# A change to a kernel

A Trainium2 kernel in Tile. Each change is traced through the code before it is run; then its result is given, and at the end why.

## The inputs

From the reference program:

~~~python
kernel_name = 'mk_flamingo_gated_d1_seqx_r4_d9c9ec'
~~~

The reference program's inputs, by name, type and shape:

~~~text
x: float32 [4, 512, 512]
ctx_1024: float32 [4, 512, 256]
g_xattn: float32 [1]
g_ffn: float32 [1]
L0_xattn_Wq: float32 [128, 256]
L0_xattn_bq: float32 [128]
L0_xattn_Wk: float32 [128, 256]
L0_xattn_bk: float32 [128]
L0_ffn_Wr: float32 [64, 512]
L0_ffn_router_bias: float32 [64]
L0_ffn_affinity: float32 [64, 4]
L0_ffn_te_W1: float32 [256, 512]
L0_ffn_te_b1: float32 [256]
L0_ffn_te_W2: float32 [4, 256]
L0_ffn_te_b2: float32 [4]
L0_ffn_Wg: float32 [64, 512, 128]
L0_ffn_Wu: float32 [64, 512, 128]
L0_ffn_Wd: float32 [64, 128, 512]
L0_ffn_Sg: float32 [2, 512, 512]
L0_ffn_Su: float32 [2, 512, 512]
L0_ffn_Sd: float32 [2, 512, 512]
~~~

## The kernel

This version passes the check below.

~~~python
from contextlib import ExitStack
import concourse.bass as bass
import concourse.tile as tile
from concourse import mybir
from concourse.bass import ds, ts
from concourse.masks import make_identity, make_upper_triangular
from concourse._compat import with_exitstack
F32 = mybir.dt.float32
F32R = mybir.dt.float32r
F16 = mybir.dt.float16
I32 = mybir.dt.int32
U32 = mybir.dt.uint32
AF = mybir.ActivationFunctionType
ALU = mybir.AluOpType
AX = mybir.AxisListType
PSUM = bass.MemoryType.PSUM
DRAM = bass.MemoryType.DRAM
P = 128
B, L, C = 4, 512, 512
CC = C // P
CX = 256
D = 128
E, K, F = 64, 4, 128
NT = B * L // P
TB = L // P
NSH, H = 2, 512
HC = NSH * H // P
HG = 2
HT = 256
ND = 4
GU = CC * 2 * F
R2 = 25
NT1 = E + R2
NOV = B * L * K // P - 1
NJ = NT1 + NOV
NOV1 = 8
S_SCORES = 5.0
S_RANKS = 2.0
S_PLACES = 5.0
S_TABLE = 12.0
S_FIRST = 7.0
S_NEXT = 2.6
S_LAST = 40.0
NA = 1
LN_EPS = 1e-5
@with_exitstack
def flamingo_kernel(
    ctx: ExitStack,
    tc: tile.TileContext,
    x, ctxT, g_xattn, g_ffn, WqT, bq, WkT, bk,
    WrT, router_bias, affT, te_W1T, te_b1, te_W2T, te_b2,
    Wexp,
    out,
):
    nc = tc.nc
    xf = x.rearrange("b t c -> (b t) c")
    of = out.rearrange("b t c -> (b t) c")
    const = ctx.enter_context(tc.tile_pool(name="const", bufs=1))
    keep = ctx.enter_context(tc.tile_pool(name="keep", bufs=1))
    small = ctx.enter_context(tc.tile_pool(name="small", bufs=3))
    dram = ctx.enter_context(tc.tile_pool(name="dram", bufs=1, space=DRAM))
    xn2_dram = dram.tile([B * L + P, C + K], F32, name="xn2_dram")
    accs = [dram.tile([B * L + P, C], F32, name=f"acc{i}") for i in range(NA)]
    ps = ctx.enter_context(tc.tile_pool(name="ps", bufs=1, space=PSUM))
    def bank(tag="mm"):
        return ps.tile([P, 512], F32, tag=tag, name=tag, bufs=3)
    def mm3(o, a, b, start, stop):
        nc.tensor.matmul(o, lhsT=a[0], rhs=b[1], start=start, stop=False)
        nc.tensor.matmul(o, lhsT=a[0], rhs=b[0], start=False, stop=False)
        nc.tensor.matmul(o, lhsT=a[1], rhs=b[0], start=False, stop=stop)
    def split(dst, src, sub=None):
        nc.scalar.copy(dst[0], src)
        (sub or nc.vector).tensor_sub(dst[1], src, dst[0].bitcast(F32))
    spare = ctx.enter_context(tc.tile_pool(name="spare", bufs=1))
    route = ctx.enter_context(ExitStack())
    rpool = route.enter_context(tc.tile_pool(name="route", bufs=1, side="right"))
    apair = ctx.enter_context(tc.tile_pool(name="apair", bufs=2))
    wraw = ctx.enter_context(tc.tile_pool(name="wraw", bufs=2))
    attn = ctx.enter_context(ExitStack())
    acon = attn.enter_context(tc.tile_pool(name="acon", bufs=1))
    early = ctx.enter_context(ExitStack())
    hpool = early.enter_context(tc.tile_pool(name="early", bufs=1, side="right"))
    apool = attn.enter_context(tc.tile_pool(name="attn", bufs=1))
    xs = [keep.tile([P, TB, C], F32, tag=f"x{b}", name=f"x_{b}") for b in range(B)]
    ctx_t = []
    def load_x(b):
        for t in range(TB):
            nc.sync.dma_start(xs[b][:, t, :], xf[ts(b * TB + t, P), :])
    def load_ctx(b):
        c_t = hpool.tile([P, 2, L], F32, tag="ctx", name=f"ctx_{b}")
        if b:
            nc.sync.dma_start(c_t, ctxT[b].rearrange("(c p) n -> p c n", p=P))
        else:
            for c in range(2):
                nc.sync.dma_start(c_t[:, c, :], ctxT[b, ts(c, P), :])
        ctx_t.append(c_t)
    wqk = hpool.tile([P, 2, 2, D], F32, tag="A", name="wqk", bufs=4)
    nc.sync.dma_start(wqk[:, 0], WqT.rearrange("(c p) d -> p c d", p=P))
    nc.sync.dma_start(wqk[:, 1], WkT.rearrange("(c p) d -> p c d", p=P))
    load_ctx(0)
    load_x(0)
    bqk = hpool.tile([P, 2], F32, name="bqk")
    nc.sync.dma_start(bqk[:, 0:1], bq.rearrange("(d o) -> d o", o=1))
    nc.sync.dma_start(bqk[:, 1:2], bk.rearrange("(d o) -> d o", o=1))
    gates = const.tile([P, 2], F32, name="gates")
    nc.sync.dma_start(gates[:, 0:1], g_xattn.rearrange("(o d) -> o d", o=1).broadcast_to([P, 1]))
    nc.sync.dma_start(gates[:, 1:2], g_ffn.rearrange("(o d) -> o d", o=1).broadcast_to([P, 1]))
    load_ctx(1)
    load_x(1)
    load_x(2)
    load_x(3)
    ident = const.tile([P, P], F32, name="ident")
    make_identity(nc, ident)
    ones = const.tile([P, P], F32, name="ones")
    nc.gpsimd.memset(ones, 1.0)
    onesh = const.tile([P, P], F16, name="onesh")
    nc.gpsimd.memset(onesh, 1.0)
    tri = const.tile([P, P], F32, name="tri")
    make_upper_triangular(nc, tri, diag=False)
    before = const.tile([P, P], F16, name="before")
    nc.gpsimd.tensor_copy(before, tri)
    identh = const.tile([P, P], F16, name="identh")
    nc.gpsimd.tensor_copy(identh, ident)
    twice = const.tile([E, 2, E], F16, name="twice")
    for i in range(2):
        nc.gpsimd.tensor_copy(twice[:, i], ident[:E, :E])
    eps = const.tile([P, 1], F32, name="eps")
    nc.gpsimd.memset(eps, LN_EPS)
    first = const.tile([P, 1], F32, name="first")
    nc.scalar.activation(first, ones[:, 0:1], AF.Sqrt)
    def iota(name, shape, pattern, cm, dt=F32, base=0):
        i = const.tile(shape, I32, name=name + "_i")
        nc.gpsimd.iota(i, pattern=pattern, base=base, channel_multiplier=cm)
        f = const.tile(shape, dt, name=name)
        nc.gpsimd.tensor_copy(f, i)
        return f
    row = iota("row", [P, NJ], [[1, NJ]], 0, F16)
    part = iota("part", [P, 1], [[1, 1]], 1)
    tok = iota("tok", [P, NT], [[P, NT]], 1, base=1)
    void = iota("void", [P, 1], [[1, 1]], 1, base=B * L + 1)
    fulls = iota("fulls", [P, NT - 1], [[P, NT - 1]], 0, base=P)
    gap = iota("gap", [P, E], [[-1, E]], 0, base=E - 1)
    gapc = iota("gapc", [P, 1], [[1, 1]], -1, base=E - 1)
    wr_f = acon.tile([P, CC, E], F32, name="wr_f")
    nc.sync.dma_start(wr_f, WrT.rearrange("(c p) e -> p c e", p=P))
    rb = rpool.tile([P, E], F32, name="rb")
    nc.sync.dma_start(rb, router_bias.rearrange("(o e) -> o e", o=1).broadcast_to([P, E]))
    aff = rpool.tile([ND, E], F32, name="aff")
    nc.sync.dma_start(aff, affT)
    w1 = acon.tile([P, CC, HT], F32, name="w1")
    nc.sync.dma_start(w1, te_W1T.rearrange("(c p) f -> p c f", p=P))
    b1 = rpool.tile([P, HT // P], F32, name="b1")
    nc.sync.dma_start(b1, te_b1.rearrange("(c p) -> p c", p=P), allow_slow_non_contiguous=True)
    w2 = rpool.tile([P, HT // P, ND], F32, name="w2")
    nc.sync.dma_start(w2, te_W2T.rearrange("(c p) d -> p c d", p=P))
    b2 = rpool.tile([1, ND], F32, name="b2")
    nc.sync.dma_start(b2, te_b2.rearrange("(o d) -> o d", o=1))
    wqk2 = [hpool.tile([P, 2, 2, D], F32R, name=f"wqk{i}") for i in "hl"]
    split(wqk2, wqk)
    wr = [acon.tile([P, CC, 2, E], F32R, name=f"wr{i}") for i in "hl"]
    def split_router():
        for i in range(2):
            split([w[:, :, i, :] for w in wr], wr_f)
    def transposed(src, dst):
        pt = ps.tile([P, CC * P], F32, tag="tr", name="tr", bufs=2)
        for c in range(CC):
            nc.tensor.transpose(pt[:, ts(c, P)], src[:, ts(c, P)], ident)
        split(dst, pt.rearrange("p (c t) -> p c t", c=CC))
    mv1 = acon.tile([P, NT, 2], F32, name="mv1")
    r1 = acon.tile([P, NT], F32, name="r1")
    nm1 = acon.tile([P, NT], F32, name="nm1")
    def stats(b):
        for t in range(TB):
            st = small.tile([P, 6], F32, tag="bnst", name="bnst")
            nc.vector.bn_stats(st, xs[b][:, t, :])
            nc.vector.bn_aggr(mv1[:, b * TB + t, :], st)
    def rsqrt(out, v, scale, n):
        w, h, q = (
            small.tile([P, n], d, tag=f"rs{i}{n}", name=f"rs{i}", bufs=1) for i, d in enumerate([F32, I32, F32])
        )
        nc.vector.tensor_scalar(w, v, scale, LN_EPS, ALU.mult, ALU.add)
        nc.vector.tensor_single_scalar(h, w.bitcast(I32), 1, op=ALU.arith_shift_right)
        nc.vector.tensor_scalar(h, h, -1.0, float(0x5F3759DF), ALU.mult, ALU.add)
        y = h.bitcast(F32)
        for i in range(3):
            nc.vector.tensor_mul(q, y, y)
            nc.vector.scalar_tensor_tensor(q, q, -0.5, w, ALU.mult, ALU.mult)
            nc.vector.scalar_tensor_tensor(out, q, 1.5, y, ALU.add, ALU.mult)
            y = out
    def rstd(lo, hi):
        if lo:
            rsqrt(r1[:, lo:hi], mv1[:, lo:hi, 1], 1.0, hi - lo)
        else:
            nc.scalar.activation(r1[:, lo:hi], mv1[:, lo:hi, 1], AF.Sqrt, bias=eps)
            nc.vector.reciprocal(r1[:, lo:hi], r1[:, lo:hi])
        nc.vector.scalar_tensor_tensor(
            nm1[:, lo:hi], mv1[:, lo:hi, 0], -1.0, r1[:, lo:hi], ALU.mult, ALU.mult
        )
    xT = [[keep.tile([P, CC, L], F32R, tag=f"xT{b}{i}", name=f"xT_{b}{i}") for i in "hl"] for b in range(B)]
    xmT = rpool.tile([P, CC, B], F32, name="xmT")
    tg = const.tile([P, 2], F32, name="tg")
    ATs = {}
    def heads(b):
        cs = [v[:, 0:2, :] for v in xT[b]]
        if b:
            split(cs, ctx_t[b], nc.gpsimd)
        else:
            for c in range(2):
                split([v[:, c, :] for v in cs], ctx_t[b][:, c, :])
        qk = []
        for i in range(2):
            pq = bank()
            for c in range(2):
                mm3(pq, [w[:, i, c, :] for w in wqk2], [v[:, c, :] for v in cs], c == 0, c == 1)
            d = [hpool.tile([P, L], F32R, tag=f"qk{i}{j}", name=f"qk{i}{j}") for j in "hl"]
            nc.scalar.activation(d[0], pq, AF.Identity, bias=bqk[:, i : i + 1])
            nc.vector.scalar_tensor_tensor(
                d[1], pq, bqk[:, i : i + 1], d[0].bitcast(F32), ALU.add, ALU.subtract
            )
            qk.append(d)
        if 0 < b < B - 1:
            load_ctx(b + 1)
        return qk
    def normed(b):
        for t in range(TB):
            xn = hpool.tile([P, C], F32, tag="xn", name="xn", bufs=3)
            i = b * TB + t
            if b:
                nc.scalar.activation(
                    xn, xs[b][:, t, :], AF.Identity, bias=nm1[:, i : i + 1], scale=r1[:, i : i + 1]
                )
            else:
                nc.vector.tensor_scalar(
                    xn, xs[b][:, t, :], mv1[:, i, 0:1], r1[:, i : i + 1], ALU.subtract, ALU.mult
                )
            transposed(xn, [v[:, :, ts(t, P)] for v in xT[b]])
    def softmax(b, qk):
        ATs[b] = [apair.tile([P, CC, C], F32R, tag=f"AT{i}", name=f"AT{i}") for i in "hl"]
        As = []
        for m in range(CC):
            pe = bank()
            mm3(pe, [v[:, ts(m, P)] for v in qk[0]], qk[1], True, True)
            nmax = small.tile([P, 1], F32, tag="nmax", name="nmax")
            nc.vector.tensor_reduce(nmax, pe, AX.X, ALU.max, negate=True)
            A = hpool.tile([P, C], F32, tag="A", name="A", bufs=4)
            z = small.tile([P, 1], F32, tag="z", name="z")
            nc.scalar.activation(A, pe, AF.Exp, bias=nmax, accum_out=z)
            rz = small.tile([P, 1], F32, tag="rz", name="rz")
            nc.vector.reciprocal(rz, z)
            nc.vector.tensor_mul(rz, rz, tg[:, 0:1])
            if b or m % 2:
                nc.gpsimd.tensor_mul(A, A, rz.to_broadcast([P, C]))
            else:
                nc.vector.tensor_scalar(A, A, rz, None, ALU.mult)
            As.append(A)
        return As
    def turned(b, m, A):
        transposed(A, [v[:, :, ts(m, P)] for v in ATs[b]])
    mids = {}
    def attended(b, t):
        if t == 0:
            mids[b] = [small.tile([P, TB], F32, tag=f"mid{i}", name=f"mid{i}", bufs=2) for i in range(3)]
        sm, sq, nm = mids[b]
        px = bank("sh")
        for c in range(CC):
            mm3(px, [v[:, c, ts(t, P)] for v in xT[b]], [v[:, c, :] for v in ATs[b]], c == 0, c == CC - 1)
        xt = xs[b][:, t, :]
        nc.vector.scalar_tensor_tensor(xt, px, 1.0, xt, ALU.mult, ALU.add, accum_out=sm[:, t : t + 1])
        nc.vector.tensor_scalar(nm[:, t : t + 1], sm[:, t : t + 1], -1.0 / C, None, ALU.mult)
        junk = apool.tile([P, C], F32, tag="xn2", name="junk", bufs=3)
        nc.scalar.activation(junk, xt, AF.Square, bias=nm[:, t : t + 1], accum_out=sq[:, t : t + 1])
        if b == B - 1:
            scaled(b, t, t + 1)
        elif t == TB - 1:
            scaled(b, 0, TB)
    def scaled(b, lo, hi):
        _, sq, nm = mids[b]
        rsqrt(sq[:, lo:hi], sq[:, lo:hi], 1.0 / C, hi - lo)
        nc.vector.tensor_mul(nm[:, lo:hi], nm[:, lo:hi], sq[:, lo:hi])
    xsums = {}
    def renormed(b, t):
        _, r2, nm = mids[b]
        xn = apool.tile([P, C], F32, tag="xn2", name="xn2", bufs=3)
        nc.scalar.activation(
            xn, xs[b][:, t, :], AF.Identity, bias=nm[:, t : t + 1], scale=r2[:, t : t + 1]
        )
        nc.sync.dma_start(xn2_dram[ts(b * TB + t, P), :C], xn)
        transposed(xn, [v[:, :, ts(t, P)] for v in xT[b]])
        if t == 0:
            xsums[b] = [xn]
        elif t == 1:
            xsum = apool.tile([P, C], F32, tag="xsum", name="xsum")
            nc.gpsimd.tensor_add(xsum, xsums[b][0], xn)
            xsums[b] = [xsum]
        elif t == 2:
            nc.gpsimd.tensor_add(xsums[b][0], xsums[b][0], xn)
        elif b < B - 1:
            nc.gpsimd.tensor_add(xsums[b][0], xsums[b][0], xn)
        else:
            xsums[b].append(xn)
    def mean(b):
        pm = bank()
        for c in range(CC):
            for i, rows in enumerate(xsums[b]):
                nc.tensor.matmul(
                    pm[:, c : c + 1], lhsT=rows[:, ts(c, P)], rhs=ones[:, 0:1], start=i == 0,
                    stop=i == len(xsums[b]) - 1,
                )
        nc.vector.tensor_scalar(xmT[:, :, b : b + 1], pm[:, :CC].unsqueeze(2), 1.0 / L, None, ALU.mult)
    raws, n_raw = [wraw], [0]
    def next_raw(cols=slice(0, GU + C)):
        raw = raws[n_raw[0] % len(raws)].tile([P, GU + C], F32, tag="raw", name="raw")
        n_raw[0] += 1
        return raw[:, cols]
    def load_weights(idx):
        raw = next_raw()
        nc.gpsimd.indirect_dma_start(
            out=raw, out_offset=None, in_=Wexp,
            in_offset=bass.IndirectOffsetOnAxis(ap=idx, axis=0),
        )
        return raw
    def split_weights(gu, dn, raw):
        split(gu, raw[:, :GU])
        split(dn, raw[:, GU:])
    shw, shraw = [], {}
    gu_cols, dn_cols = slice(0, GU), slice(GU, GU + C)
    def shared_load(g, i, cols):
        shraw[i] = next_raw(cols)
        nc.sync.dma_start(shraw[i], Wexp[ts(E + g * HG + i, P), cols])
    def shared_split(i, cols):
        split([v[:, cols] for v in shw[i]], shraw[i])
    def shared_weights():
        for i in range(HG):
            shw.append([apair.tile([P, CC * C], F32R, tag=f"AT{j}", name=f"shw{j}") for j in "hl"])
            for cols in (gu_cols, dn_cols):
                shared_load(0, i, cols)
                shared_split(i, cols)
    def cleared():
        zero = acon.tile([P, C + K], F32, name="zero")
        nc.vector.memset(zero, 0.0)
        nc.sync.dma_start(xn2_dram[ds(B * L, P), :], zero)
        for a in accs:
            for i in range(NT + 1):
                nc.sync.dma_start(a[ts(i, P), :], zero[:, :C])
    def encoded(lo, hi):
        nb = hi - lo
        h1 = small.tile([P, HT // P, nb], F32, tag="h1", name="h1", bufs=1)
        pb = bank()
        p1 = [pb[:, ts(f, nb)] for f in range(HT // P)]
        p2, p3, p4 = pb[:nb, ds(16, ND)], pb[:ND, ds(24, nb)], pb[:, ds(E, nb * E)]
        for f in range(HT // P):
            for c in range(CC):
                nc.tensor.matmul(
                    p1[f], lhsT=w1[:, c, ts(f, P)], rhs=xmT[:, c, lo:hi], start=c == 0, stop=c == CC - 1
                )
        for f in range(HT // P):
            nc.scalar.activation(h1[:, f, :], p1[f], AF.Gelu, bias=b1[:, f : f + 1])
        for f in range(HT // P):
            nc.tensor.matmul(p2, lhsT=h1[:, f, :], rhs=w2[:, f, :], start=f == 0, stop=False)
        nc.tensor.matmul(p2, lhsT=ones[0:1, :nb], rhs=b2, start=False, stop=True)
        tmax = small.tile([nb, 1], F32, tag="tmax", name="tmax", bufs=1)
        nc.vector.tensor_reduce(tmax, p2, AX.X, ALU.max, negate=True)
        td = small.tile([nb, ND], F32, tag="td", name="td", bufs=1)
        tz = small.tile([nb, 1], F32, tag="tz", name="tz", bufs=1)
        nc.scalar.activation(td, p2, AF.Exp, bias=tmax, accum_out=tz)
        nc.vector.reciprocal(tz, tz)
        nc.vector.tensor_scalar(td, td, tz, 0.5, ALU.mult, ALU.mult)
        nc.tensor.transpose(p3, td, ident[:nb, :nb])
        tdT = rtmp.tile([ND, nb, P], F32, tag="tdT", name="tdT")
        nc.vector.tensor_copy(tdT, p3.unsqueeze(2).to_broadcast([ND, nb, P]))
        for b in range(nb):
            nc.tensor.matmul(p4[:, ts(b, E)], lhsT=tdT[:, b, :], rhs=aff, start=True, stop=True)
        return p4.rearrange("p (b e) -> p b e", b=nb)
    cums = {}
    eb = [P, TB, K, E]
    ohs = {}
    def logits(b):
        pl = bank()
        for c in range(CC):
            mm3(pl, [w[:, c].rearrange("p i e -> p (i e)") for w in wr], [v[:, c, :] for v in xT[b]],
                c == 0, c == CC - 1)
        lT = rtmp.tile([E, L], F32, tag="junk", name="lT", bufs=2)
        nc.scalar.copy(lT, pl[:E])
        plt = bank()
        for t in range(TB):
            nc.tensor.transpose(plt[:, ts(t, E)], lT[:, ts(t, P)], ident[:E, :E])
        nc.scalar.copy(lg[:, ts(b, TB), :], plt[:, : TB * E].rearrange("p (t e) -> p t e", t=TB))
    def scored(b, dom):
        tb = ts(b, TB)
        l = lg[:, tb, :]
        nc.vector.tensor_add(l, l, dom.to_broadcast([P, TB, E]))
        nc.gpsimd.tensor_add(sels[:, tb, :], l, rb.unsqueeze(1).to_broadcast([P, TB, E]))
    def marked(o, v):
        shape = [o.shape[0], o.shape[1], o.shape[2] // 2, 2]
        nc.vector.tensor_tensor(
            o.rearrange("p i (n u) -> p i n u", u=2),
            row[:, : o.shape[2]].rearrange("p (n u) -> p n u", u=2).unsqueeze(1).to_broadcast(shape),
            v.unsqueeze(2).to_broadcast(shape), ALU.is_equal,
        )
    def chosen(b):
        tb = ts(b, TB)
        sel = sels[:, tb, :]
        m8 = small.tile([P, TB, 8], F32, tag="m8", name="m8")
        i8 = small.tile([P, TB, 8], U32, tag="i8", name="i8")
        for t in range(TB):
            nc.vector.max(m8[:, t, :], sel[:, t, :])
            nc.vector.max_index(i8[:, t, :], m8[:, t, :], sel[:, t, :])
        idx = small.tile([P, TB, K, 2], F16, tag="idx", name="idx")
        nc.vector.tensor_copy(idx, i8[:, :, :K].unsqueeze(3).to_broadcast([P, TB, K, 2]))
        ohb = ohs[b] = rtmp.tile(eb, F16, tag="oh", name="oh", bufs=4)
        marked(ohb.rearrange("p t k e -> p (t k) e"), idx.rearrange("p t k i -> p (t k) i"))
    def ranked(b):
        tb = ts(b, TB)
        ohb = ohs[b]
        pr = bank()
        prv = pr[:, : TB * E].rearrange("p (t e) -> p t e", t=TB)
        for k in range(K):
            nc.tensor.matmul(prv, lhsT=before, rhs=ohb[:, :, k, :], start=k == 0, stop=False)
        if b:
            nc.tensor.matmul(
                prv, lhsT=onesh[0:1, :], rhs=cums[b - 1].unsqueeze(1).to_broadcast([1, TB, E]),
                start=False, stop=False,
            )
        for t in range(TB - 1):
            m = TB - 1 - t
            for k in range(K):
                nc.tensor.matmul(
                    prv[:, t + 1 :], lhsT=onesh,
                    rhs=ohb[:, t, k, :].unsqueeze(1).to_broadcast([P, m, E]), start=False,
                    stop=t == TB - 2 and k == K - 1,
                )
        pq = ps.tile([P, TB * 2 * P], F16, tag="mm", name="mmh", bufs=3)
        for i in range(TB * 2):
            nc.tensor.transpose(pq[:, ts(i, P)], ohb[:, i // 2, ds(i % 2 * 2, 2), :].rearrange("p k e -> p (k e)"), identh)
        nc.scalar.copy(ohT[:, b], pq)
        rank = rtmp.tile([P, TB, E], F16, tag="rank", name="rank", bufs=2)
        nc.scalar.copy(rank, prv)
        pc = bank()
        for t in range(TB):
            for k in range(K):
                nc.tensor.matmul(
                    pc[:1, :E], lhsT=onesh[:, 0:1], rhs=ohb[:, t, k, :], start=t == 0 and k == 0,
                    stop=t == TB - 1 and k == K - 1 and b == 0,
                )
        if b:
            nc.tensor.matmul(pc[:1, :E], lhsT=onesh[0:1, 0:1], rhs=cums[b - 1], start=False, stop=True)
        cums[b] = small.tile([1, E], F16, tag="cum", name="cum", bufs=2)
        nc.vector.tensor_copy(cums[b], pc[:1, :E])
        junk2 = rtmp.tile(eb, F16, tag="junk", name="junk2", bufs=2)
        nc.vector.tensor_tensor(junk2, ohb, rank.unsqueeze(2).to_broadcast(eb), ALU.mult)
        nc.vector.reduce_sum(rk[:, tb, :], junk2, AX.X)
        nc.vector.tensor_copy(rki[:, tb, :], rk[:, tb, :])
        nc.vector.tensor_single_scalar(qi[:, tb, :], rki[:, tb, :], 7, op=ALU.arith_shift_right)
        nc.vector.tensor_single_scalar(ri[:, tb, :], rki[:, tb, :], P - 1, op=ALU.bitwise_and)
        nc.vector.tensor_copy(qf[:, tb, :], qi[:, tb, :])
        nc.vector.tensor_copy(rh[:, tb], ri[:, tb, :].unsqueeze(3).to_broadcast([P, TB, K, 2]))
    late_sums = []
    def sums():
        while late_sums:
            nc.vector.reduce_sum(*late_sums.pop(), AX.X)
    def exps():
        lmax = rtmp.tile([P, NT], F32, name="lmax")
        nc.vector.tensor_reduce(lmax, lg, AX.X, ALU.max, negate=True)
        for i in range(NT):
            nc.scalar.activation(
                lg[:, i, :], lg[:, i, :], AF.Exp, bias=lmax[:, i : i + 1], accum_out=zs[:, i : i + 1]
            )
    def probed(b, i):
        half = [P, TB // 2, K, E]
        junk = rtmp.tile(half, F32, tag="junk", name="junk", bufs=2)
        sums()
        at = ds(b * TB + i * (TB // 2), TB // 2)
        nc.gpsimd.tensor_tensor(
            junk, ohs[b][:, ts(i, TB // 2)], lg[:, at, :].unsqueeze(2).to_broadcast(half), ALU.mult
        )
        late_sums.append((prob[:, at, :], junk))
    stats(0)
    rstd(0, TB)
    qk = heads(0)
    nc.scalar.activation(tg, gates, AF.Tanh)
    normed(0)
    As = {0: softmax(0, qk)}
    qk = heads(1)
    for m in range(CC):
        turned(0, m, As[0][m])
    stats(1)
    rstd(TB, 2 * TB)
    As[1] = softmax(1, qk)
    normed(1)
    for b in range(2, B):
        stats(b)
    rstd(2 * TB, NT)
    for b in range(B - 1):
        for t in range(TB):
            if b:
                renormed(b - 1, t)
            turned(b + 1, t, As[b + 1][t])
            attended(b, t)
            if b > 1 and t == 0:
                mean(b - 2)
            if b + 2 < B and t == 1:
                qk = heads(b + 2)
        if b + 2 < B:
            normed(b + 2)
            As[b + 2] = softmax(b + 2, qk)
        if b == 0:
            split_router()
    early.close()
    rtmp = route.enter_context(tc.tile_pool(name="rtmp", bufs=1, side="right"))
    def each(name, dt=F32, pool=rtmp):
        return pool.tile([P, NT, K], dt, tag=name, name=name)
    lg = rtmp.tile([P, NT, E], F32, name="lg")
    sels = rtmp.tile([P, NT, E], F32, name="sels")
    zs = rtmp.tile([P, NT], F32, name="zs")
    ohT = rtmp.tile([P, B, TB * 2 * P], F16, name="ohT")
    prob, rk = each("prob"), each("rk")
    rki, qi, ri = each("rki", I32), each("qi", I32), each("ri", I32)
    qf, rh = each("qf"), rtmp.tile([P, NT, K, 2], F16, name="rh")
    def shared_hidden(g, b, i, u, half, pp):
        w = shw[i]
        if not half:
            pp.append(bank("sh"))
        for c in range(half * 2, half * 2 + 2):
            mm3(pp[u], [v[:, ds(c * 2 * F + u * F, F)] for v in w], [v[:, c, :] for v in xT[b]],
                c == 0, c == CC - 1)
        if not half:
            return
        if not u:
            s = spare.tile([P, L], F32, tag="s0", name="s0", bufs=1)
            nc.scalar.activation(s, pp[0], AF.Silu)
            pp[0] = s
        else:
            s = pp[0]
            nc.vector.tensor_mul(s, s, pp[1])
            split([v[:, GU + C :] for v in w], s)
    def shared_out(g, b, t):
        po = bank("sh")
        for i in range(HG):
            w = shw[i]
            mm3(po, [v[:, ds(GU + C + t * P, P)] for v in w], [v[:, GU : GU + C] for v in w],
                i == 0, i == HG - 1)
        xt = xs[b][:, t, :]
        nc.vector.scalar_tensor_tensor(xt, po, tg[:, 1:2], xt, ALU.mult, ALU.add)
        if g == HC // HG - 1:
            if ends[0]:
                ends[0](b, t)
            else:
                ready[b, t] = 1
    ends, ready = [None], {}
    units, outs = [], []
    for g in range(HC // HG):
        more = g < HC // HG - 1
        for b in range(B):
            for i in range(HG):
                renew = more and b == B - 1
                pp = []
                for u in range(2):
                    units += [(1.3, shared_hidden, g, b, i, u, half, pp) for half in range(2)]
                    if outs:
                        units += outs
                        if g and not b:
                            for j in range(HG):
                                units += [(0.0, shared_load, g, j, dn_cols), (0.0, shared_split, j, dn_cols)]
                        outs = []
                    if renew and not u:
                        units.append((0.0, shared_load, g + 1, i, gu_cols))
                if renew:
                    units.append((0.0, shared_split, i, gu_cols))
            outs = [(1.3, shared_out, g, b, t) for t in range(TB)]
            if b == B - 1 and not more:
                units += outs
                outs = []
    total = sum(u[0] for u in units)
    done, at = [0.0], [0]
    def shared(us):
        while at[0] < len(units) and done[0] < us:
            w, f, *args = units[at[0]]
            f(*args)
            done[0] += w
            at[0] += 1
    mean(B - 3)
    for t in range(TB):
        renormed(B - 2, t)
        attended(B - 1, t)
        if t:
            renormed(B - 1, t - 1)
        if t == 0:
            dom = encoded(0, 2)
        if t == 1:
            shared_weights()
            cleared()
            for b in range(2):
                logits(b)
                scored(b, dom[:, b : b + 1, :])
        if t == 2:
            chosen(0)
        if t == 3:
            ranked(0)
            chosen(1)
    mean(B - 2)
    logits(2)
    renormed(B - 1, TB - 1)
    mean(B - 1)
    dom = encoded(2, 4)
    logits(B - 1)
    ranked(1)
    shared(S_SCORES)
    for b in range(2, B):
        scored(b, dom[:, b - 2 : b - 1, :])
    for b in range(2, B):
        chosen(b)
        shared(S_SCORES + S_RANKS * (2 * b + 1))
        ranked(b)
        shared(S_SCORES + S_RANKS * (2 * b + 2))
    exps()
    for b in range(B):
        for i in range(2):
            probed(b, i)
    attn.close()
    experts = ctx.enter_context(ExitStack())
    epool = experts.enter_context(tc.tile_pool(name="exp", bufs=1))
    slots = ctx.enter_context(ExitStack())
    shared(S_SCORES + S_RANKS * 2 * B + S_PLACES)
    spool = slots.enter_context(tc.tile_pool(name="slots", bufs=1))
    hrs = []
    for i in range(NT):
        hr = spool.tile([P, K, P], F16, tag="hr", name="hr", bufs=NT)
        marked(hr, rh[:, i])
        nc.scalar.activation(hr, hr, AF.Copy, scale=tok[:, i : i + 1])
        hrs.append(hr)
    def col(name, dt=F32, n=1):
        return spool.tile([E, n], dt, tag=name, name=name, bufs=1)
    pn = bank()
    nc.tensor.matmul(pn[:E, 0:1], lhsT=cums[B - 1], rhs=onesh[0:1, 0:1], start=True, stop=True)
    nc.tensor.matmul(pn[:E, ds(E, E)], lhsT=onesh[0:1, :E], rhs=cums[B - 1], start=True, stop=True)
    cnt = col("cnt")
    nc.vector.tensor_copy(cnt, pn[:E, 0:1])
    keys = col("keys", n=E)
    nc.vector.scalar_tensor_tensor(keys, pn[:E, ds(E, E)], float(E), gap[:E], ALU.mult, ALU.add)
    key = col("key")
    nc.vector.scalar_tensor_tensor(key, cnt, float(E), gapc[:E], ALU.mult, ALU.add)
    place = col("place")
    nc.vector.scalar_tensor_tensor(
        keys, keys, key, ones[:E, :E], ALU.is_gt, ALU.mult, accum_out=place
    )
    two = col("two")
    nc.vector.tensor_single_scalar(two, place, float(R2), op=ALU.is_lt)
    lim = col("lim")
    nc.vector.scalar_tensor_tensor(lim, two, -float(P), cnt, ALU.mult, ALU.add)
    over = col("over", n=NT - 1)
    nov = col("nov")
    nc.vector.scalar_tensor_tensor(
        over, fulls[:E, :], lim, ones[:E, : NT - 1], ALU.is_lt, ALU.mult, accum_out=nov
    )
    pv = bank()
    nc.tensor.matmul(pv[:E, 0:1], lhsT=tri[:E, :E], rhs=nov, start=True, stop=True)
    tiles = col("tiles", F16, 2)
    nc.vector.scalar_tensor_tensor(tiles[:, 0:1], place, float(R2), place, ALU.min, ALU.add)
    nc.vector.scalar_tensor_tensor(
        tiles[:, 1:2], pv[:E, 0:1], float(NT1 - 1), two, ALU.add, ALU.subtract
    )
    pd = bank()
    nc.tensor.matmul(pd[:, :2], lhsT=twice.rearrange("e i f -> e (i f)"), rhs=tiles, start=True, stop=True)
    pair = small.tile([P, 2, 2], F16, tag="pair", name="pair", bufs=1)
    nc.vector.memset(pair, 0.0)
    for i in range(2):
        nc.vector.tensor_copy(pair[ts(i, E), i, :], pd[ts(i, E), :2])
    def each_late(name, dt=F32):
        return each(name, dt, spool)
    pt = bank()
    for i in range(NT * 2):
        nc.tensor.matmul(
            pt[:, ts(i, 4)], lhsT=ohT[:, i // (2 * TB), ts(i % (2 * TB), P)],
            rhs=pair.rearrange("p i n -> p (i n)"), start=True, stop=True,
        )
    both = pt[:, : NT * K * 2].rearrange("p (t k n) -> p t k n", t=NT, k=K)
    base, far, jf = each_late("base"), each_late("far"), each_late("jf")
    nc.vector.tensor_copy(base, both[:, :, :, 0])
    nc.vector.tensor_scalar(far, base, float(2 * R2), 1.0, ALU.is_lt, ALU.add)
    nc.vector.tensor_tensor(far, qf, far, ALU.is_ge)
    nc.vector.tensor_sub(jf, both[:, :, :, 1], base)
    nc.vector.tensor_mul(jf, jf, far)
    nc.vector.tensor_add(base, base, qf)
    nc.vector.tensor_add(jf, jf, base)
    jh = spool.tile([P, NT, K, 2], F16, name="jh")
    nc.vector.tensor_copy(jh, jf.unsqueeze(3).to_broadcast([P, NT, K, 2]))
    spot = col("spot", F16, E)
    nc.vector.tensor_scalar(spot, row[:E, :E], place, None, ALU.is_equal)
    partb = col("partb", F16, P)
    nc.vector.tensor_scalar(partb, ones[:E, :], part[:E], None, ALU.mult)
    end = col("end")
    nc.vector.tensor_add(end, pv[:E, 0:1], nov)
    past = col("past", F16, NOV)
    nc.vector.tensor_scalar(past, row[:E, :NOV], end, None, ALU.is_ge)
    pe = bank()
    nc.tensor.matmul(pe[:, :E], lhsT=partb, rhs=spot, start=True, stop=True)
    nc.tensor.matmul(pe[:, ds(E, NOV)], lhsT=onesh[:E, :], rhs=past, start=True, stop=True)
    nc.tensor.matmul(pe[0:1, ds(E + NOV, 1)], lhsT=nov, rhs=ones[:E, 0:1], start=True, stop=True)
    n_ov = epool.tile([1, 1], I32, name="n_ov")
    nc.vector.tensor_copy(n_ov, pe[0:1, ds(E + NOV, 1)])
    wrow = spool.tile([P, E + NOV], F32, name="wrow")
    nc.vector.tensor_scalar(wrow, pe[:, : E + NOV], float(E - 1), float(P), ALU.min, ALU.mult)
    widx = epool.tile([P, E + NOV], I32, name="widx")
    nc.vector.tensor_scalar(widx, wrow, part, None, ALU.add)
    runs = [((i + 0.5) / R2, i, [2 * i, 2 * i + 1]) for i in range(R2)]
    runs += [((i + 0.5) / (E - R2), R2 + i, [2 * R2 + i]) for i in range(E - R2)]
    runs = [r[1:] for r in sorted(runs)] + [(E + i, [NT1 + i]) for i in range(NOV1)]
    def load_run(i):
        return load_weights(widx[:, i : i + 1])
    raw0 = [load_run(r[0]) for r in runs[:2]]
    sums()
    wts = rtmp.tile([P, NT, K], F32, name="wts")
    den = rtmp.tile([P, NT], F32, name="den")
    nc.vector.reciprocal(zs, zs)
    nc.vector.tensor_tensor(wts, prob, zs.unsqueeze(2).to_broadcast([P, NT, K]), ALU.mult)
    nc.vector.reduce_sum(den, wts, AX.X)
    nc.vector.tensor_scalar(den, den, 1e-8, None, ALU.add)
    nc.vector.reciprocal(den, den)
    nc.vector.tensor_tensor(wts, wts, den.unsqueeze(2).to_broadcast([P, NT, K]), ALU.mult)
    nc.vector.tensor_scalar(wts, wts, tg[:, 1:2], None, ALU.mult)
    nc.sync.dma_start(xn2_dram[: B * L, C:].rearrange("(i p) k -> p i k", p=P), wts)
    ptk = [bank() for _ in range(2)]
    for i in range(NT):
        hj = spool.tile([P, K, NJ], F16, tag="hj", name="hj", bufs=2)
        marked(hj, jh[:, i])
        for k in range(K):
            nc.tensor.matmul(
                ptk[k // 2][:, ds(k % 2 * NJ, NJ)], lhsT=hrs[i][:, k, :], rhs=hj[:, k, :],
                start=i == 0 and k % 2 == 0, stop=i == NT - 1 and k % 2 == 1,
            )
        if i % 4 == 3:
            shared(S_SCORES + S_RANKS * 2 * B + S_PLACES + S_TABLE * (i + 1) / NT)
    mine = epool.tile([P, NJ, K], F16, name="mine")
    toks = spool.tile([P, NJ, 2], F32, name="toks")
    for i in range(2):
        v = ptk[i][:, : 2 * NJ].rearrange("p (k j) -> p j k", k=2)
        nc.vector.tensor_single_scalar(mine[:, :, ts(i, 2)], v, 0.0, op=ALU.is_gt)
        nc.vector.reduce_sum(toks[:, :, i], v, AX.X)
    nc.vector.tensor_add(toks[:, :, 0], toks[:, :, 0], toks[:, :, 1])
    nc.vector.tensor_scalar(toks[:, :, 1], toks[:, :, 0], 0.0, void, ALU.is_equal, ALU.mult)
    tidx = epool.tile([P, NJ], I32, name="tidx")
    nc.vector.scalar_tensor_tensor(tidx, toks[:, :, 0], -1.0, toks[:, :, 1], ALU.add, ALU.add)
    slots.close()
    route.close()
    late = ctx.enter_context(ExitStack())
    n_raw[0] = 2
    raws[:] = [wraw, wraw, late.enter_context(tc.tile_pool(name="wraw2", bufs=1, side="right"))]
    epool2 = late.enter_context(tc.tile_pool(name="exp2", bufs=2, side="right"))
    n_over = nc.values_load(n_ov[0:1, 0:1], min_val=0, max_val=NOV)
    def rows_of(j):
        xg = epool2.tile([P, C + K], F32, tag="xg", name="xg", bufs=3)
        nc.gpsimd.indirect_dma_start(
            out=xg, out_offset=None, in_=xn2_dram,
            in_offset=bass.IndirectOffsetOnAxis(ap=tidx[:, j : j + 1], axis=0),
        )
        return j, xg
    def turned_rows(j, xg):
        xgT = [epool2.tile([P, CC, P], F32R, tag=f"xgT{i}", name=f"xgT{i}", bufs=2) for i in "hl"]
        transposed(xg, xgT)
        junk = small.tile([P, K], F32, tag="junkw", name="junkw")
        wt = small.tile([P, 1], F32, tag="wt", name="wt", bufs=5)
        nc.vector.scalar_tensor_tensor(junk, xg[:, C:], 1.0, mine[:, j, :], ALU.mult, ALU.mult, accum_out=wt)
        return xgT, wt
    def weights_of(raw):
        gu = [epool2.tile([P, GU], F32R, tag=f"gu{j}", name=f"gu{j}", bufs=2) for j in "hl"]
        dn = [epool2.tile([P, C], F32R, tag=f"dn{j}", name=f"dn{j}", bufs=3) for j in "hl"]
        split_weights(gu, dn, raw)
        return gu, dn
    def hidden_of(xgT, gu):
        pg = ps.tile([P, 512], F32, tag="mm", name="pg", bufs=3)
        for c in range(CC):
            mm3(pg[:, : 2 * F], [v[:, c, :] for v in xgT], [v[:, ts(c, 2 * F)] for v in gu],
                c == 0, c == CC - 1)
        s = epool2.tile([P, F], F32, tag="se", name="se", bufs=2)
        nc.scalar.activation(s, pg[:, :F], AF.Silu)
        nc.vector.tensor_mul(s, s, pg[:, F : 2 * F])
        return pg, s
    def turned_hidden(pg, s):
        nc.tensor.transpose(pg[:, ds(2 * F, P)], s, ident)
        h = [epool2.tile([P, P], F32R, tag=f"he{i}", name=f"he{i}", bufs=2) for i in "hl"]
        split(h, pg[:, ds(2 * F, P)])
        return h
    def outputs_of(j, h, dn, wt):
        py = bank()
        mm3(py, h, dn, True, True)
        y = epool2.tile([P, C], F32, tag="y", name="y", bufs=2)
        nc.scalar.activation(y, py, AF.Copy, scale=wt)
        nc.gpsimd.indirect_dma_start(
            out=accs[scattered[0] % NA], out_offset=bass.IndirectOffsetOnAxis(ap=tidx[:, j : j + 1], axis=0),
            in_=y, in_offset=None, compute_op=ALU.add,
        )
        scattered[0] += 1
    scattered = [0]
    def routed(runs, between=lambda n: None, first=False):
        steps = [(r, j) for r, (i, tiles) in enumerate(runs) for j in tiles]
        load = lambda r: load_run(runs[r][0])
        n_of, n_runs = len(steps), len(runs)
        raw = dict(enumerate(raw0)) if first else {r: load(r) for r in range(min(2, n_runs))}
        rows = {n: rows_of(steps[n][1]) for n in range(min(4, n_of))}
        ws = {0: weights_of(raw.pop(0))}
        if first:
            shared(done[0] + S_FIRST)
        turn = {n: turned_rows(*rows.pop(n)) for n in range(min(2, n_of))}
        if first:
            shared(done[0] + S_NEXT)
        hid = {}
        for n, (r, j) in enumerate(steps):
            if n == 0 or steps[n - 1][0] != r:
                if r + 2 < n_runs:
                    raw[r + 2] = load(r + 2)
                if r + 1 < n_runs:
                    ws[r + 1] = weights_of(raw.pop(r + 1))
            xgT, wt = turn.pop(n)
            hid[n] = hidden_of(xgT, ws[r][0]), wt
            h = turned_hidden(*hid[n - 1][0]) if n else None
            if n + 2 < n_of:
                turn[n + 2] = turned_rows(*rows.pop(n + 2))
            if n + 4 < n_of:
                rows[n + 4] = rows_of(steps[n + 4][1])
            between(n + 1)
            if n:
                outputs_of(steps[n - 1][1], h, ws[steps[n - 1][0]][1], hid.pop(n - 1)[1])
        h = turned_hidden(*hid[n][0])
        outputs_of(j, h, ws[r][1], hid[n][1])
    n_tiles = sum(len(r[1]) for r in runs)
    at0, at1 = done[0] + S_FIRST + S_NEXT, total - S_LAST
    pe = {mybir.EngineType.PE}
    with tc.manual_schedule(engines=pe):
        routed(runs, lambda n: shared(at0 + (at1 - at0) * n / n_tiles), True)
    shared(at1 + 12.0)
    with tc.If(n_over > NOV1):
        with tc.manual_schedule(engines=pe):
            routed([(E + i, [NT1 + i]) for i in range(NOV1, NOV)])
    late.close()
    last = ctx.enter_context(tc.tile_pool(name="last", bufs=4, side="right"))
    def stored(b, t):
        ready[b, t] = ready.get((b, t), 0) + 1
        if ready[b, t] == 2:
            nc.sync.dma_start(of[ts(b * TB + t, P), :], xs[b][:, t, :])
    loads = {}
    for b in range(B):
        for i, a in enumerate(accs):
            yk = loads[b, i] = last.tile([P, TB, C], F32, tag="yk", name="yk")
            nc.sync.dma_start(yk, a[ds(b * L, L), :].rearrange("(t p) c -> p t c", p=P))
    def summed(b):
        for t in range(TB):
            for i in range(NA):
                nc.vector.tensor_add(xs[b][:, t, :], xs[b][:, t, :], loads[b, i][:, t, :])
            stored(b, t)
    ends[0] = stored
    for b in range(B):
        shared(done[0] + 5.0)
        summed(b)
    shared(total)
def kernel(**inputs):
    import numpy as np
    import concourse.bacc as bacc
    from concourse.bass_utils import run_bass_kernel_spmd
    a = {n: np.asarray(v) for n, v in inputs.items()}
    def chunked(g, u, d):
        n = g.shape[0]
        gu = np.stack([g.reshape(n, CC, P, F), u.reshape(n, CC, P, F)], axis=3)
        return np.concatenate([gu.transpose(0, 2, 1, 3, 4).reshape(n, P, GU), d], axis=2)
    def hidden(w):
        return w.reshape(NSH, C, H // F, F).transpose(0, 2, 1, 3).reshape(HC, C, F)
    experts = np.concatenate(
        [
            chunked(a["L0_ffn_Wg"], a["L0_ffn_Wu"], a["L0_ffn_Wd"]),
            chunked(hidden(a["L0_ffn_Sg"]), hidden(a["L0_ffn_Su"]), a["L0_ffn_Sd"].reshape(HC, F, C)),
        ]
    ).reshape((E + HC) * P, GU + C)
    arrays = {
        "x": a["x"],
        "ctxT": a["ctx_1024"].transpose(0, 2, 1),
        "g_xattn": a["g_xattn"],
        "g_ffn": a["g_ffn"],
        "WqT": a["L0_xattn_Wq"].T,
        "bq": a["L0_xattn_bq"],
        "WkT": a["L0_xattn_Wk"].T,
        "bk": a["L0_xattn_bk"],
        "WrT": a["L0_ffn_Wr"].T,
        "router_bias": a["L0_ffn_router_bias"],
        "affT": a["L0_ffn_affinity"].T,
        "te_W1T": a["L0_ffn_te_W1"].T,
        "te_b1": a["L0_ffn_te_b1"],
        "te_W2T": a["L0_ffn_te_W2"].T,
        "te_b2": a["L0_ffn_te_b2"],
        "experts": experts,
    }
    arrays = {f"in_{n}": np.ascontiguousarray(v) for n, v in arrays.items()}
    nc = bacc.Bacc("TRN2", target_bir_lowering=False, num_devices=1)
    args = [
        nc.dram_tensor(n, v.shape, mybir.dt.from_np(v.dtype), kind="ExternalInput").ap()
        for n, v in arrays.items()
    ]
    args.append(nc.dram_tensor("out_0", (B, L, C), F32, kind="ExternalOutput").ap())
    with tile.TileContext(nc) as tc:
        flamingo_kernel(tc, *args)
    r = run_bass_kernel_spmd(nc, [arrays], core_ids=[0])
    return r.results[0]["out_0"]
~~~

## The check

Each version is built for the chip and then run in the instruction-level simulator with its race detector on. The run must end, and the outputs must be finite and agree with the reference within bounds. A version can fail by a data race, a semaphore race, a deadlock, NaN or inf, wrong values, a read of memory that it has not written, or a refusal by the build. The simulator fills memory that was never written with NaN and refuses most reads of bytes that still belong to an earlier tile. Tile gives a tile its slot at its first write; tiles of one tag take their slots in the order in which the code first writes them, while other ready work may be reordered; a deadlock over slots is found when the kernel is built.

## Change 1, to the kernel above

~~~diff
--- before.py
+++ after.py
@@ -34,6 +34,14 @@
 NOV = B * L * K // P - 1
 NJ = NT1 + NOV
 NOV1 = 8
+XP0 = 0
+XP1 = 0
+XP2 = 2
+AS0 = 1
+AS1 = 2
+AS2 = 2
+ST0 = 0
+RB = 2
 S_SCORES = 5.0
 S_RANKS = 2.0
 S_PLACES = 5.0
@@ -47,7 +55,7 @@
 def flamingo_kernel(
     ctx: ExitStack,
     tc: tile.TileContext,
-    x, ctxT, g_xattn, g_ffn, WqT, bq, WkT, bk,
+    x, xcols, ctxT, g_xattn, g_ffn, WqT, bq, WkT, bk,
     WrT, router_bias, affT, te_W1T, te_b1, te_W2T, te_b2,
     Wexp,
     out,
@@ -82,33 +90,38 @@
     hpool = early.enter_context(tc.tile_pool(name="early", bufs=1, side="right"))
     apool = attn.enter_context(tc.tile_pool(name="attn", bufs=1))
     xs = [keep.tile([P, TB, C], F32, tag=f"x{b}", name=f"x_{b}") for b in range(B)]
-    ctx_t = []
+    xT = [[keep.tile([P, CC, L], F32R, tag=f"xT{b}{i}", name=f"xT_{b}{i}") for i in "hl"] for b in range(B)]
+    ctx_t = {}
     def load_x(b):
         for t in range(TB):
             nc.sync.dma_start(xs[b][:, t, :], xf[ts(b * TB + t, P), :])
-    def load_ctx(b):
-        c_t = hpool.tile([P, 2, L], F32, tag="ctx", name=f"ctx_{b}")
-        if b:
-            nc.sync.dma_start(c_t, ctxT[b].rearrange("(c p) n -> p c n", p=P))
-        else:
-            for c in range(2):
-                nc.sync.dma_start(c_t[:, c, :], ctxT[b, ts(c, P), :])
-        ctx_t.append(c_t)
+    def load_split(dst, src, sub):
+        raw = hpool.tile([P, L], F32, tag="raws", name="raws", bufs=RB)
+        nc.sync.dma_start(raw, src)
+        split(dst, raw, sub)
+    def columns(b):
+        for c in range(CC):
+            load_split(
+                [v[:, c, :] for v in xT[b]], xcols[b, ts(c, P), :],
+                nc.gpsimd if c >= [XP0, XP1, XP2, XP2][b] else nc.vector,
+            )
+    def load_ctx(b, sub):
+        ctx_t[b] = [hpool.tile([P, 2, L], F32R, tag=f"ctx{i}", name=f"ctx{i}_{b}", bufs=2) for i in "hl"]
+        for c in range(2):
+            load_split([v[:, c, :] for v in ctx_t[b]], ctxT[b, ts(c, P), :], sub)
     wqk = hpool.tile([P, 2, 2, D], F32, tag="A", name="wqk", bufs=4)
     nc.sync.dma_start(wqk[:, 0], WqT.rearrange("(c p) d -> p c d", p=P))
     nc.sync.dma_start(wqk[:, 1], WkT.rearrange("(c p) d -> p c d", p=P))
-    load_ctx(0)
-    load_x(0)
+    wqk2 = [hpool.tile([P, 2, 2, D], F32R, name=f"wqk{i}") for i in "hl"]
+    split(wqk2, wqk)
+    load_ctx(0, nc.vector)
     bqk = hpool.tile([P, 2], F32, name="bqk")
     nc.sync.dma_start(bqk[:, 0:1], bq.rearrange("(d o) -> d o", o=1))
     nc.sync.dma_start(bqk[:, 1:2], bk.rearrange("(d o) -> d o", o=1))
     gates = const.tile([P, 2], F32, name="gates")
     nc.sync.dma_start(gates[:, 0:1], g_xattn.rearrange("(o d) -> o d", o=1).broadcast_to([P, 1]))
     nc.sync.dma_start(gates[:, 1:2], g_ffn.rearrange("(o d) -> o d", o=1).broadcast_to([P, 1]))
-    load_ctx(1)
-    load_x(1)
-    load_x(2)
-    load_x(3)
+    load_ctx(1, nc.vector)
     ident = const.tile([P, P], F32, name="ident")
     make_identity(nc, ident)
     ones = const.tile([P, P], F32, name="ones")
@@ -127,7 +140,7 @@
     eps = const.tile([P, 1], F32, name="eps")
     nc.gpsimd.memset(eps, LN_EPS)
     first = const.tile([P, 1], F32, name="first")
-    nc.scalar.activation(first, ones[:, 0:1], AF.Sqrt)
+    nc.scalar.activation(first, ones[:, 0:1], AF.Exp)
     def iota(name, shape, pattern, cm, dt=F32, base=0):
         i = const.tile(shape, I32, name=name + "_i")
         nc.gpsimd.iota(i, pattern=pattern, base=base, channel_multiplier=cm)
@@ -155,8 +168,6 @@
     nc.sync.dma_start(w2, te_W2T.rearrange("(c p) d -> p c d", p=P))
     b2 = rpool.tile([1, ND], F32, name="b2")
     nc.sync.dma_start(b2, te_b2.rearrange("(o d) -> o d", o=1))
-    wqk2 = [hpool.tile([P, 2, 2, D], F32R, name=f"wqk{i}") for i in "hl"]
-    split(wqk2, wqk)
     wr = [acon.tile([P, CC, 2, E], F32R, name=f"wr{i}") for i in "hl"]
     def split_router():
         for i in range(2):
@@ -168,7 +179,7 @@
         split(dst, pt.rearrange("p (c t) -> p c t", c=CC))
     mv1 = acon.tile([P, NT, 2], F32, name="mv1")
     r1 = acon.tile([P, NT], F32, name="r1")
-    nm1 = acon.tile([P, NT], F32, name="nm1")
+    shift = const.tile([P, NT], F32, name="shift")
     def stats(b):
         for t in range(TB):
             st = small.tile([P, 6], F32, tag="bnst", name="bnst")
@@ -188,56 +199,38 @@
             nc.vector.scalar_tensor_tensor(out, q, 1.5, y, ALU.add, ALU.mult)
             y = out
     def rstd(lo, hi):
-        if lo:
-            rsqrt(r1[:, lo:hi], mv1[:, lo:hi, 1], 1.0, hi - lo)
-        else:
-            nc.scalar.activation(r1[:, lo:hi], mv1[:, lo:hi, 1], AF.Sqrt, bias=eps)
-            nc.vector.reciprocal(r1[:, lo:hi], r1[:, lo:hi])
-        nc.vector.scalar_tensor_tensor(
-            nm1[:, lo:hi], mv1[:, lo:hi, 0], -1.0, r1[:, lo:hi], ALU.mult, ALU.mult
-        )
-    xT = [[keep.tile([P, CC, L], F32R, tag=f"xT{b}{i}", name=f"xT_{b}{i}") for i in "hl"] for b in range(B)]
+        rsqrt(r1[:, lo:hi], mv1[:, lo:hi, 1], 1.0, hi - lo)
+        nc.vector.tensor_scalar(shift[:, lo:hi], mv1[:, lo:hi, 0], tg[:, 0:1], -1.0, ALU.mult, ALU.mult)
+        nc.vector.tensor_mul(shift[:, lo:hi], shift[:, lo:hi], r1[:, lo:hi])
     xmT = rpool.tile([P, CC, B], F32, name="xmT")
     tg = const.tile([P, 2], F32, name="tg")
     ATs = {}
     def heads(b):
-        cs = [v[:, 0:2, :] for v in xT[b]]
-        if b:
-            split(cs, ctx_t[b], nc.gpsimd)
-        else:
-            for c in range(2):
-                split([v[:, c, :] for v in cs], ctx_t[b][:, c, :])
+        cs = ctx_t.pop(b)
         qk = []
         for i in range(2):
             pq = bank()
             for c in range(2):
                 mm3(pq, [w[:, i, c, :] for w in wqk2], [v[:, c, :] for v in cs], c == 0, c == 1)
-            d = [hpool.tile([P, L], F32R, tag=f"qk{i}{j}", name=f"qk{i}{j}") for j in "hl"]
+            if b:
+                d = [hpool.tile([P, L], F32R, tag=f"qk{i}{j}", name=f"qk{i}{j}") for j in "hl"]
+            else:
+                raw = wraw.tile([P, GU + C], F32R, tag="raw", name="qk0")
+                d = [raw[:, ts(j, L)] for j in range(2)]
             nc.scalar.activation(d[0], pq, AF.Identity, bias=bqk[:, i : i + 1])
             nc.vector.scalar_tensor_tensor(
                 d[1], pq, bqk[:, i : i + 1], d[0].bitcast(F32), ALU.add, ALU.subtract
             )
             qk.append(d)
-        if 0 < b < B - 1:
-            load_ctx(b + 1)
+        if b + 2 < B:
+            load_ctx(b + 2, nc.gpsimd)
         return qk
-    def normed(b):
-        for t in range(TB):
-            xn = hpool.tile([P, C], F32, tag="xn", name="xn", bufs=3)
-            i = b * TB + t
-            if b:
-                nc.scalar.activation(
-                    xn, xs[b][:, t, :], AF.Identity, bias=nm1[:, i : i + 1], scale=r1[:, i : i + 1]
-                )
-            else:
-                nc.vector.tensor_scalar(
-                    xn, xs[b][:, t, :], mv1[:, i, 0:1], r1[:, i : i + 1], ALU.subtract, ALU.mult
-                )
-            transposed(xn, [v[:, :, ts(t, P)] for v in xT[b]])
     def softmax(b, qk):
         ATs[b] = [apair.tile([P, CC, C], F32R, tag=f"AT{i}", name=f"AT{i}") for i in "hl"]
         As = []
         for m in range(CC):
+            if b == 1:
+                turned(0, m, As0[m])
             pe = bank()
             mm3(pe, [v[:, ts(m, P)] for v in qk[0]], qk[1], True, True)
             nmax = small.tile([P, 1], F32, tag="nmax", name="nmax")
@@ -248,8 +241,11 @@
             rz = small.tile([P, 1], F32, tag="rz", name="rz")
             nc.vector.reciprocal(rz, z)
             nc.vector.tensor_mul(rz, rz, tg[:, 0:1])
-            if b or m % 2:
+            w = [AS0, AS1, AS2, AS2][b]
+            if w == 2:
                 nc.gpsimd.tensor_mul(A, A, rz.to_broadcast([P, C]))
+            elif w == 1:
+                nc.scalar.mul(A, A, rz)
             else:
                 nc.vector.tensor_scalar(A, A, rz, None, ALU.mult)
             As.append(A)
@@ -265,7 +261,10 @@
         for c in range(CC):
             mm3(px, [v[:, c, ts(t, P)] for v in xT[b]], [v[:, c, :] for v in ATs[b]], c == 0, c == CC - 1)
         xt = xs[b][:, t, :]
-        nc.vector.scalar_tensor_tensor(xt, px, 1.0, xt, ALU.mult, ALU.add, accum_out=sm[:, t : t + 1])
+        i = b * TB + t
+        nc.vector.scalar_tensor_tensor(
+            xt, px, r1[:, i : i + 1], xt, ALU.mult, ALU.add, accum_out=sm[:, t : t + 1]
+        )
         nc.vector.tensor_scalar(nm[:, t : t + 1], sm[:, t : t + 1], -1.0 / C, None, ALU.mult)
         junk = apool.tile([P, C], F32, tag="xn2", name="junk", bufs=3)
         nc.scalar.activation(junk, xt, AF.Square, bias=nm[:, t : t + 1], accum_out=sq[:, t : t + 1])
@@ -336,12 +335,13 @@
                 shared_load(0, i, cols)
                 shared_split(i, cols)
     def cleared():
-        zero = acon.tile([P, C + K], F32, name="zero")
+        zero = spare.tile([P, C], F32, tag="s0", name="zero", bufs=1)
         nc.vector.memset(zero, 0.0)
-        nc.sync.dma_start(xn2_dram[ds(B * L, P), :], zero)
+        for cols in (ds(0, C), ds(C, K)):
+            nc.sync.dma_start(xn2_dram[ds(B * L, P), cols], zero[:, : cols.size])
         for a in accs:
             for i in range(NT + 1):
-                nc.sync.dma_start(a[ts(i, P), :], zero[:, :C])
+                nc.sync.dma_start(a[ts(i, P), :], zero)
     def encoded(lo, hi):
         nb = hi - lo
         h1 = small.tile([P, HT // P, nb], F32, tag="h1", name="h1", bufs=1)
@@ -474,34 +474,37 @@
             junk, ohs[b][:, ts(i, TB // 2)], lg[:, at, :].unsqueeze(2).to_broadcast(half), ALU.mult
         )
         late_sums.append((prob[:, at, :], junk))
-    stats(0)
-    rstd(0, TB)
     qk = heads(0)
+    qk1 = heads(1)
     nc.scalar.activation(tg, gates, AF.Tanh)
-    normed(0)
-    As = {0: softmax(0, qk)}
-    qk = heads(1)
-    for m in range(CC):
-        turned(0, m, As[0][m])
-    stats(1)
-    rstd(TB, 2 * TB)
-    As[1] = softmax(1, qk)
-    normed(1)
-    for b in range(2, B):
-        stats(b)
-    rstd(2 * TB, NT)
+    columns(0)
+    load_x(0)
+    As0 = softmax(0, qk)
+    if not ST0:
+        stats(0)
+        rstd(0, TB)
+    As = {1: softmax(1, qk1)}
+    if ST0:
+        stats(0)
+        rstd(0, TB)
+    columns(1)
+    load_x(1)
     for b in range(B - 1):
         for t in range(TB):
             if b:
                 renormed(b - 1, t)
             turned(b + 1, t, As[b + 1][t])
             attended(b, t)
+            if t == 1:
+                stats(b + 1)
+                rstd((b + 1) * TB, (b + 2) * TB)
             if b > 1 and t == 0:
                 mean(b - 2)
             if b + 2 < B and t == 1:
                 qk = heads(b + 2)
         if b + 2 < B:
-            normed(b + 2)
+            columns(b + 2)
+            load_x(b + 2)
             As[b + 2] = softmax(b + 2, qk)
         if b == 0:
             split_router()
@@ -845,7 +848,10 @@
     def summed(b):
         for t in range(TB):
             for i in range(NA):
-                nc.vector.tensor_add(xs[b][:, t, :], xs[b][:, t, :], loads[b, i][:, t, :])
+                nc.vector.scalar_tensor_tensor(
+                    xs[b][:, t, :], loads[b, i][:, t, :], shift[:, b * TB + t : b * TB + t + 1], xs[b][:, t, :],
+                    ALU.add, ALU.add,
+                )
             stored(b, t)
     ends[0] = stored
     for b in range(B):
@@ -871,6 +877,7 @@
     ).reshape((E + HC) * P, GU + C)
     arrays = {
         "x": a["x"],
+        "xcols": a["x"].transpose(0, 2, 1),
         "ctxT": a["ctx_1024"].transpose(0, 2, 1),
         "g_xattn": a["g_xattn"],
         "g_ffn": a["g_ffn"],
~~~

### Trace

1. Hunks in order.
   - Constants `XP*`, `AS*`, `ST0`, `RB` are added, and so is an argument `xcols`.
   - `xT` moves earlier. `load_split` uses tag `raws` with 2 slots, `columns` fills `xT[b]` from DRAM, and `load_ctx` splits into tags `ctxh`/`ctxl` with 2 slots each.
   - The `wqk2` split moves up, and `first` uses Exp.
   - `nm1` goes and `shift` (const) comes. `rstd` always uses `rsqrt`.
   - `heads` reads `ctx_t`, and for b=0 puts q and k in `wraw` tag `raw`. `normed` is gone.
   - `softmax(1)` interleaves `turned(0, m, ...)`, and the scaling engine changes per b.
   - `attended` scales by `r1`. `zero` moves to `spare` tag `s0`. The main order changes. `summed` adds `shift`. The host supplies `xcols`.

2. Algebra. The old product was Σ r(x−μ)·A, where every row of A sums to tanh(g) after `rz`·`tg`. That equals r·(x·A) − r·μ·tg.
   - The new `attended` computes `px * r1 + xt`. `rstd` sets `shift` to mean·tg·(−1), then times r1, which is exactly the missing term.
   - Does the missing shift disturb the second norm? It is constant along C for each token. `sm` sums the unshifted xt and `nm` and `sq` come from the same xt, so the norm removes it.
   - `shared_out` only adds to `xs`. `summed` adds `shift[:, b*TB+t]` once per (b,t), since NA = 1. The output is complete and routing sees the same `xn2` up to rounding.

3. Who writes `xT` before `attended`?
   - `columns(0)` and `columns(1)` run before the loop, `columns(2)` at the end of trip b=0 and `columns(3)` at the end of b=1. Each c writes `v[:, c, :]` for c=0..3 from `xcols[b, ts(c,P), :]`, shape [128, 512], channels on partitions, which matches the old transpose.
   - `renormed(b, t)` overwrites `xT[b]` tokens only after `attended(b, t)`. In the tail, `renormed(B-1, t-1)` follows `attended(B-1, t-1)`.

4. Statistics.
   - `stats(0); rstd(0,TB)` follow `load_x(0)` and come before `attended(0,0)`. `tg` is written by the Tanh before them.
   - In the loop, t=1 of b=0 does stats(1), b=1 does stats(2) and b=2 does stats(3). `load_x(3)` was issued at the end of b=1. `attended(b+1)`, the first to alter `xs[b+1]`, comes later each time. So `mv1` sees raw x and `r1` is ready.

5. Slots of `ctxh`/`ctxl`.
   - ctx 0 and 1 fill both. ctx 2 is requested at the end of `heads(0)`, after the last matmul reading ctx 0. ctx 3 follows the matmuls of `heads(1)`. `heads(2)` runs in b=0 at t=1 and `heads(3)` in b=1, so each pop finds its key.
   - `raws`: tile n needs the copy and subtract of tile n−2 or of tile n−1. Their destinations are free `xT` or a ctx slot whose readers are earlier in the code. All waits point backward, so no cycle forms.

6. Tag `A`, 4 slots: wqk, then A0..A2 of batch 0. A3 takes wqk's slot after `split(wqk2, wqk)`. Could `softmax(1)` wait on itself? At m it first runs `turned(0, m, As0[m])`, which releases one tile, and only then writes its own A. `As0` is bound when `softmax(0)` returns. AT slots: ATs[0] and ATs[1] occupy the two, and ATs[2] is first written at b=1, after all of `attended(0, ·)`.

7. Tag `raw` in `wraw` has 2 slots, and `heads(0)` takes exactly two. Columns 0:1024 are written, and only those are read through `ts(j, L)`. The third user is `shared_load` in `shared_weights`, long after `softmax(0)` has read them. `n_raw` is unaffected because `heads(0)` calls `wraw.tile` directly and not `next_raw`.

8. Space during the early phase, bytes per partition, rounded to 32.
   - keep 98304; const 4640 including shift 64; small 2400; spare 2048; rpool 672; apair 32768; wraw 12288.
   - acon 1024+4096+4096+128+64 = 9408.
   - early: A 8192, bqk 32, wqk2 4096, qk 8192, ctx 4·4096 = 16384, raws 4096, sum 40992.
   - apool 8192. Total 211712.
   - The Trainium skill's SBUF page gives about 208 KiB usable, roughly 212992, so 1280 bytes remain by that rough figure.
   - The late phase sums to base 152448 + late pools 56368 + epool 2368 = 211184. The previous version needed 32 more there: 96 for the now unused `rs*8` tags, less 64 for `shift`. The early peak is therefore only about 496 bytes above what was already accepted.

9. `cleared`: `zero` is [P, 512] in `s0`. The memset precedes the DMAs, and the later `s` tiles wait for those DMAs. Columns 0:512 and 512:516 of the padding rows are both covered, so a void row gather reads written bytes. `cols.size` needs `ds` to return an object with that field. The definition is not shown, so nothing rests on it.

10. Operand legality.
    - `scalar_tensor_tensor(xt, px, r1[:, i:i+1], xt, ...)` has one PSUM tensor input, and the Vector rules accept a [P,1] scalar.
    - `rstd` mixes a pointer scalar with an immediate, which is allowed. `summed` reads only SBUF.
    - `nc.scalar.mul(A, A, rz)` passes a [P,1] scale. The ACTIVATE page in the Trainium skill allows scale as a per-partition pointer operand.
    - GpSimd touches only SBUF in `load_split` and `softmax`. DMA accesses stay in SBUF and DRAM.

11. Argument order: the `arrays` keys go x, xcols, ctxT, matching the signature. `eps` is written and no longer read, which is harmless.

12. Weighing. No stale or unwritten read and no forward slot wait was found. The riskiest new access is q/k of batch 0 in `wraw`, closed by `d = [raw[:, ts(j, L)] for j in range(2)]` being fully written before `softmax(0, qk)`. The tightest point is SBUF space, with about 1,200 bytes left. Smaller doubts are `cols.size` and the wrapper `scalar.mul`. The forecast is a pass.

Verdict before the run: it passes the check (chance of passing: 87 in 100).

### Result

The version passed the check.

## Why change 1 passed

A near version was refused by the build:

~~~text
ValueError: Not enough space for pool "attn" with 8 kb per partition, max_allocated=0 in MemoryType.SB. There was 3.0625 kb per partition left
  Pool allocated at kernel.py:86
  line 888, in kernel: flamingo_kernel(tc, *args)
~~~

From that version to this one (the hunks that bear on the fault; 8 others are left out):

~~~diff
--- before.py
+++ after.py
@@ -35,5 +35,12 @@
 NJ = NT1 + NOV
 NOV1 = 8
-XPOOL = 2
+XP0 = 0
+XP1 = 0
+XP2 = 2
+AS0 = 1
+AS1 = 2
+AS2 = 2
+ST0 = 0
+RB = 2
 S_SCORES = 5.0
 S_RANKS = 2.0
@@ -91,15 +96,24 @@
         for t in range(TB):
             nc.sync.dma_start(xs[b][:, t, :], xf[ts(b * TB + t, P), :])
-    def load_cols(b):
+    def load_split(dst, src, sub):
+        raw = hpool.tile([P, L], F32, tag="raws", name="raws", bufs=RB)
+        nc.sync.dma_start(raw, src)
+        split(dst, raw, sub)
+    def columns(b):
         for c in range(CC):
-            nc.sync.dma_start(xT[b][1][:, c, :].bitcast(F32), xcols[b, ts(c, P), :])
-    def load_ctx(b):
+            load_split(
+                [v[:, c, :] for v in xT[b]], xcols[b, ts(c, P), :],
+                nc.gpsimd if c >= [XP0, XP1, XP2, XP2][b] else nc.vector,
+            )
+    def load_ctx(b, sub):
         ctx_t[b] = [hpool.tile([P, 2, L], F32R, tag=f"ctx{i}", name=f"ctx{i}_{b}", bufs=2) for i in "hl"]
         for c in range(2):
-            nc.sync.dma_start(ctx_t[b][1][:, c, :].bitcast(F32), ctxT[b, ts(c, P), :])
+            load_split([v[:, c, :] for v in ctx_t[b]], ctxT[b, ts(c, P), :], sub)
     wqk = hpool.tile([P, 2, 2, D], F32, tag="A", name="wqk", bufs=4)
     nc.sync.dma_start(wqk[:, 0], WqT.rearrange("(c p) d -> p c d", p=P))
     nc.sync.dma_start(wqk[:, 1], WkT.rearrange("(c p) d -> p c d", p=P))
-    load_ctx(0)
+    wqk2 = [hpool.tile([P, 2, 2, D], F32R, name=f"wqk{i}") for i in "hl"]
+    split(wqk2, wqk)
+    load_ctx(0, nc.vector)
     bqk = hpool.tile([P, 2], F32, name="bqk")
     nc.sync.dma_start(bqk[:, 0:1], bq.rearrange("(d o) -> d o", o=1))
@@ -206,5 +213,9 @@
             for c in range(2):
                 mm3(pq, [w[:, i, c, :] for w in wqk2], [v[:, c, :] for v in cs], c == 0, c == 1)
-            d = [hpool.tile([P, L], F32R, tag=f"qk{i}{j}", name=f"qk{i}{j}", bufs=2) for j in "hl"]
+            if b:
+                d = [hpool.tile([P, L], F32R, tag=f"qk{i}{j}", name=f"qk{i}{j}") for j in "hl"]
+            else:
+                raw = wraw.tile([P, GU + C], F32R, tag="raw", name="qk0")
+                d = [raw[:, ts(j, L)] for j in range(2)]
             nc.scalar.activation(d[0], pq, AF.Identity, bias=bqk[:, i : i + 1])
             nc.vector.scalar_tensor_tensor(
@@ -327,10 +336,11 @@
                 shared_split(i, cols)
     def cleared():
-        zero = acon.tile([P, C + K], F32, name="zero")
+        zero = spare.tile([P, C], F32, tag="s0", name="zero", bufs=1)
         nc.vector.memset(zero, 0.0)
-        nc.sync.dma_start(xn2_dram[ds(B * L, P), :], zero)
+        for cols in (ds(0, C), ds(C, K)):
+            nc.sync.dma_start(xn2_dram[ds(B * L, P), cols], zero[:, : cols.size])
         for a in accs:
             for i in range(NT + 1):
-                nc.sync.dma_start(a[ts(i, P), :], zero[:, :C])
+                nc.sync.dma_start(a[ts(i, P), :], zero)
     def encoded(lo, hi):
         nb = hi - lo
~~~

The tightest place is SBUF while `early` and `attn` are both open. The deciding rule, from the message, is that `apool` must fit in what remains. It needs 8192 bytes: three `xn2` slots (6144) plus `xsum` (2048). The near version had 3.0625 kb left, 3136 bytes.

There, `bufs=2` on four `qk` tags cost 16384 bytes. Here batch 0 uses `d = [raw[:, ts(j, L)] for j in range(2)]` in the two existing `wraw` slots, and later batches use single `qk` slots, saving 8192. The new `raws` tag with `RB = 2` takes back 4096. Moving `zero` from `acon` into the existing `s0` slot frees 2064 bytes, 2080 if padded. The net gain of the printed hunks is 6176, so by them 9312 bytes are available and 1120 remain; the eight hunks left out could change that remainder. With the `qk`/`raws` change alone only 7232 would be free, so the `zero` move is also needed; that variant was not run.

The borrowed storage is sound in order: `softmax(0, qk)` reads the two `raw` slots before `shared_weights` takes them again, and the `s0` tag makes `s` wait for the DMAs that read `zero`. The omitted mean returns as `shift` in `summed`.

On a chip. No chip run of this version is shown, and a pass in the simulator leaves that open.

The trace in hindsight. The forecast was right. Step 8 decided it, with steps 2 and 7 covering the algebra and the borrowed slots.

Step 8, "so 1280 bytes remain": the message and the differing lines give 3136 + 6176 − 8192 = 1120. The source of the other 160 bytes is not printed. The step's own sum of the listed pools is right, and eight hunks of the near version are left out, so the printed evidence does not settle which remainder is exact.

Step 8, "late pools 56368": under its own rounding three `xg` slots take 6240, not 6192, giving 56416. Hence "211184" should be 211232, and "about 496 bytes" should be 448.

Step 9 left `cols.size` open and step 12 left `scalar.mul` open; the pass settles that both build and simulate.

To carry over. When a change adds slots or moves tiles between SBUF pools, total every pool open at the tightest moment in bytes, and check that each borrowed slot's last reader precedes its next writer in the code.
